# A change to a kernel

A Trainium2 kernel in raw Bass. Each change is traced through the code before it is run; then its result is given, and at the end why.

## The inputs

From the reference program:

~~~python
kernel_name = 'mk_perceiver_d2_seqx_r8_5d47d2'
~~~

The reference program's inputs, by name, type and shape:

~~~text
x: float32 [2, 128, 256]
ctx_2048: float32 [2, 2048, 256]
itok_BxS_0_1023: int32 [2, 128]
L0_xattn_W_kvc: float32 [256, 64]
L0_xattn_W_dq: float32 [256, 96]
L0_xattn_W_uq: float32 [96, 2048]
L0_xattn_W_qr: float32 [96, 1024]
L0_xattn_W_uk: float32 [64, 2048]
L0_xattn_W_kr: float32 [64, 64]
L0_xattn_W_uv: float32 [64, 2048]
L0_xattn_W_o: float32 [2048, 256]
L0_attn_W_in: float32 [1024, 256]
L0_attn_conv_w: float32 [512, 4]
L0_attn_conv_b: float32 [512]
L0_attn_W_x: float32 [160, 512]
L0_attn_W_dt: float32 [512, 128]
L0_attn_b_dt: float32 [512]
L0_attn_A_log: float32 [512, 16]
L0_attn_Dp: float32 [512]
L0_attn_W_out: float32 [256, 512]
L0_ffn_W1: float32 [1024, 256]
L0_ffn_W2: float32 [256, 1024]
L1_xattn_Wq: float32 [256, 256]
L1_xattn_bq: float32 [256]
L1_xattn_Wkv: float32 [256, 512]
L1_xattn_bkv: float32 [512]
L1_xattn_Wp: float32 [256, 256]
L1_xattn_bp: float32 [256]
L1_attn_weight_qkv: float32 [768, 256]
L1_attn_weight_out: float32 [256, 256]
L1_ffn_router_weight: float32 [8, 256]
L1_ffn_sh_gate: float32 [1024, 256]
L1_ffn_sh_up: float32 [1024, 256]
L1_ffn_sh_down: float32 [256, 1024]
L1_ffn_r_gate: float32 [128, 256]
L1_ffn_r_up: float32 [128, 256]
L1_ffn_r_down: float32 [256, 128]
~~~

## The kernel

This version passes the check below. Parts that the changes do not touch are left out, as marked.

~~~python
from contextlib import ExitStack
import concourse.bass as bass
from concourse import mybir
ALU = mybir.AluOpType
ACT = mybir.ActivationFunctionType
AX = mybir.AxisListType
F32 = mybir.dt.float32
BF16 = mybir.dt.bfloat16
F16 = mybir.dt.float16
U8 = mybir.dt.uint8
I32 = mybir.dt.int32
P = 128
B, L, D = 2, 128, 256
T = B * L
CH = D // P
NKEY = 2048
KEYS = B * NKEY
# ... lines 18 to 20 left out
H = 16
HD, KVC, QC, R = 128, 64, 96, 64
# ... lines 23 to 25 left out
NG = T // GQ
GB = NG // B
# ... lines 28 to 30 left out
DI, DS, DC, DR = 512, 16, 4, 128
ET = DI // P
# ... lines 33 to 38 left out
CK = 512
CT = CK // P
NC = KEYS // CK
KT = KEYS // P
# ... lines 43 to 46 left out
W0A = H * QC + H * KVC + D + R
W0Q = CH * QC + CH * 2 * R + H * R
W0B = H * KVC + H * D
W1 = CH * 2 * DI + ET * (DR + S3) + DI + ET * D + ET * (DC + 3 + DS) + CH * 2 * D + D + CH
# ... lines 51 to 53 left out
KT_AT = 25880
VT_AT = KT_AT + KEYS
# ... lines 56 to 62 stand in the diff
    return sum(on_vector(k // 4, k % 4) for k in range(n + 1))
class Chain:
    def __init__(self, engine, semaphore):
        self.engine, self.semaphore, self.n, self.off = engine, semaphore, 0, 0
# ... lines 67 to 70 left out
def perceiver_kernel(nc, x_d, seg_d, segrep_d, ctx_d, ctxT_d, rope_d, cst_d, w0a_d, w0q_d, w0b_d, w1_d, w2_d, w3_d, fill_d, out_d):
    with ExitStack() as ctx:
        def sb(name, shape, dt=F32):
            return ctx.enter_context(nc.sbuf_tensor(name, shape, dt))
        def sem(name):
            return ctx.enter_context(nc.semaphore(name))
        def dram(name, shape, dt):
            return nc.dram_tensor(name, shape, dt).ap()
        ps = ctx.enter_context(nc.psum_tensor("ps", [P, 8, 512], F32))
# ... lines 80 to 82 left out
        hmask = cst[:, 275:283]
# ... lines 84 to 95 left out
        w1 = sb("w1", [P, W1])
# ... lines 97 to 99 left out
        def phase(start=0):
            at[0] = start
        def take(shape, dt=F32, rows=P):
            n = 1
            for s in shape:
                n *= s
            words = n if dt in (F32, I32) else (n + 1) // 2 if dt in (BF16, F16) else n // 4
            a = arena[0:rows, at[0]:at[0] + words]
            at[0] += words
            assert at[0] <= ARENA, (at[0], ARENA)
            if dt != F32:
                a = a.bitcast(dt)
            if len(shape) > 1:
                names = "abcd"[:len(shape)]
                a = a.rearrange(f"p ({' '.join(names)}) -> p {' '.join(names)}",
                                **{k: s for k, s in zip(names[1:], shape[1:])})
            return a
# ... lines 117 to 121 left out
        w_kcat = w0q[:, CH * QC:CH * (QC + 2 * R)].rearrange("p (c n) -> p c n", c=CH)
# ... lines 123 to 157 left out
        mT = take([B * CH])
        assert at[0] <= VT_AT
        phase(g_at)
        pT = take([NG, P])
        phase(r_at)
        oT = take([PAIRS, T])
        phase(gT_at)
        kvg = take([NG, KVC])
        phase()
        krow = take([B, WIN, 2 * KVC])
        assert at[0] <= W0A
        phase(qall_at)
        w_vo = take([PAIRS, D])
        taken = [0]
        def part(n):
            taken[0] += n
            return w1[:, taken[0] - n:taken[0]]
# ... lines 175 to 177 left out
        w_out = part(ET * D).rearrange("p (c n) -> p c n", c=ET)
        conv_at = taken[0]
# ... lines 180 to 185 stand in the diff
        phase()
        xpad = take([ET, B, LP])
        zT = take([ET * T])
        acc = take([ET, T])
        th = take([ET * T])
        xc = take([ET * T])
        dtT = take([T])
        bcT = take([T], rows=S3)
# ... lines 194 to 199 left out
        hc = take([2, ET, T])
# ... lines 201 to 208 left out
        ksc = take([NC * CT * H])
# ... lines 210 to 215 left out
        phase(KT_AT)
        kT = take([CH, KEYS], BF16)
        vT_at = at[0]
        assert vT_at == VT_AT
        vT = take([CH, KEYS])
        vmx = take([CH, NC + 1])
# ... lines 222 to 229 stand in the diff
        hq = take([FT, T])
        aT = take([FT, T])
        assert at[0] <= w2_at
        phase()
        s_sb = [take([KEYS]), arena[:, w2_at:w2_at + KEYS], w1[:, 0:KEYS]]
        p8 = take([2, KEYS * 2], U8)
        ksb = [take([KEYS]), take([KEYS])][::-1]
# ... lines 237 to 245 left out
        assert cx_at == w2_at + KEYS
        w3_at = cx_at
        phase(w3_at)
# ... lines 249 to 255 left out
        qz = [take([H // 2, T], BF16)]
# ... lines 257 to 267 left out
        qT2 = take([CH, T], BF16)
# ... lines 269 to 272 left out
        phase(ptr_at)
        qint = take([B, D], BF16)
        phase()
# ... lines 276 to 292 left out
        ga = take([2, T])
        hT = take([FT + 1, T])
        assert at[0] <= 2 * KEYS
        pe_step = sem("pe_step")
        (QLAT, WABS, MLAT, LAST_TAPS, DLAT, DLIN0, DLIN1, DBC, B_ROWS, Q_PS0, Q_PS1, Q_TR0, Q_TR1, ON_TR0, ON_TR1, VALUE0_MADE, Q_MADE,
         KEYS_MADE, VALUES_MADE, OA_TR0, OA_TR1, LOGITS) = range(1, 23)
        added_out = sem("added_out")
        MIX_OUT, FF_OUT, X_OUT, SA_OUT = range(0, 4 * B, B)
        ld_seg = sem("ld_seg")
# ... lines 302 to 310 left out
        kc_sb = sem("kc_sb")
# ... lines 312 to 317 stand in the diff
        dbx_ready = sem("dbx_ready")
        hc_made = sem("hc_made")
# ... lines 320 to 325 left out
        skip_read = sem("skip_read")
# ... lines 327 to 337 left out
        qT_sb = sem("qT_sb")
# ... lines 339 to 344 stand in the diff
        st_bc = sem("st_bc")
# ... lines 346 to 359 left out
        hc_used = [sem(f"hc_used{k}") for k in range(2)]
        th_done = sem("th_done")
        delta_ready = sem("delta_ready")
# ... lines 363 to 366 left out
        bk3_ready = sem("bk3_ready")
# ... lines 368 to 388 left out
        wvo_sb = sem("wvo_sb")
        pt_tr = sem("pt_tr")
        pt_sb = sem("pt_sb")
        v_sb = sem("v_sb")
# ... lines 393 to 406 left out
        vr_tr = sem("vr_tr")
# ... lines 408 to 421 left out
        dve_chain = sem("dve_chain")
# ... lines 423 to 426 left out
        sc_ps = sem("sc_ps")
# ... lines 428 to 446 left out
        def bank(k, at_, n, row=0, rows=P):
            return ps[row:row + rows, k, at_:at_ + n]
# ... lines 449 to 452 left out
        def _(sp):
            sp.dma_start(xres[:, :, :], x_d).then_inc(ld_x, 16)
            sp.dma_start(cst[:, :], cst_d).then_inc(ld_cst, 16)
            sp.dma_start(seg_i[:, :], seg_d).then_inc(ld_seg, 16)
            sp.dma_start(w0a[:, 0:HALF_A], w0a_d[:, 0:HALF_A]).then_inc(ld_w0a[0], 16)
            sp.dma_start(w0q[:, :], w0q_d).then_inc(ld_w0q, 16)
            sp.dma_start(w0a[:, HALF_A:W0A], w0a_d[:, HALF_A:W0A]).then_inc(ld_w0a[1], 16)
            sp.dma_start(segg_i[:, :], segrep_d).then_inc(ld_segg, 16)
            sp.wait_ge(got_rope[1], 16)
            columns_d = ctxT_d.rearrange("p (c k) -> p c k", c=CH)
            for b in range(B):
                for c in range(CH):
                    sp.dma_start(vT[:, c, b * NKEY:(b + 1) * NKEY], columns_d[:, c, b * NKEY:(b + 1) * NKEY]).then_inc(ld_cT, 16)
            sp.dma_start(w0b[:, :], w0b_d).then_inc(ld_w0b, 16)
            def key_rows(b):
                sp.wait_ge(kc_sb, 3 * b + 3)
# ... lines 469 to 479 stand in the diff
                    sp.wait_ge(dbx_ready, n - 3)
                sp.dma_start(bcb[:, n % 4, :], bc_scr[n:n + 1, 0, :].partition_broadcast(P).rearrange("p o t -> p (o t)"))\
                  .then_inc(ld_b[n % 4], 16)
            sp.dma_start(w2[:, :], w2_d).then_inc(ld_w2, 16)
            sp.dma_start(arena[:, w3_at:w3_at + w3a], w3_d[:, 0:w3a]).then_inc(ld_w3a, 16)
            sp.wait_ge(dt_sb, 2)
            sp.dma_start(bc_scr.rearrange("s a t -> a s t"), bcT[0:2 * DS, :]).then_inc(st_bc, 16)
            sp.wait_ge(st_bc, 16)
            for n in range(2, DS):
                inputs(n)
            sp.wait_ge(th_done, 2)
            sp.dma_start(p8.rearrange("p a n -> p (a n)").bitcast(F32), fill_d.partition_broadcast(P).rearrange("p o n -> p (o n)"))\
              .then_inc(ld_p8, 16)
            sp.wait_ge(ksT_sb, 1)
            for a in range(2 * CT):
                sp.dma_start(ks_scr.rearrange("h (j a p) -> a h j p", a=2 * CT, p=P)[a], ksT[a * H:(a + 1) * H, :, :])\
                  .then_inc(st_ks, 16)
            sp.wait_ge(st_ks, 16 * 2 * CT)
            def head_scales(h):
# ... lines 499 to 508 stand in the diff
            for b in range(B):
                sp.wait_ge(y_ready, b + 1)
                sp.dma_start(out_d[:, b, :], xres[:, b, :]).then_inc(st_out, 16)
            sp.wait_ge(st_out, 16 * B)
        @block.gpsimd
        def _(pool):
# ... lines 515 to 528 left out
                pool.indirect_dma_start(rrow[:, b, :], None, rope_d, bass.IndirectOffsetOnAxis(ap=idx[:, B + b:B + b + 1], axis=0))\
                    .then_inc(got_rope[b], 16)
# ... lines 531 to 537 stand in the diff
            pool.tensor_tensor(rest3[0:S3, :], b_k[0:S3, :], bk3[0:S3, :], ALU.subtract).then_inc(bk3_part, 1)
            pool.wait_ge(bk3_part, 2)
            pool.tensor_copy(bk3[2 * DS:4 * DS, :], rest3[2 * DS:4 * DS, :]).then_inc(bk3_ready, 1)
# ... lines 541 to 544 left out
            pool.tensor_copy(bk3[4 * DS:S3, :], rest3[4 * DS:S3, :]).then_inc(bk3_ready, 1)
            pool.wait_ge(bk3_ready, 2)
            def scales_of(i):
# ... lines 548 to 555 stand in the diff
                pool.tensor_scalar(diag[:, n, :], ident, conv_w[:, ET - 1, n:n + 1], None, ALU.mult).then_inc(diag_made, 1)
            scales_of(1)
# ... lines 558 to 569 left out
            def input_of(i, s):
                n = 2 * i + s
                pool.wait_ge(ld_b[n % 4], 16 * ((n + 2) // 4))
# ... lines 573 to 593 stand in the diff
                root(3, b)
            pool.memset(neg1024[:, :], -1024.0).then_inc(neg_set, 1)
            def exponent(u):
# ... lines 597 to 601 left out
                pool.tensor_scalar(mx2[:, slot:slot + 1], mx1[:, slot:slot + 1], chunk[3], -1.0, ALU.max, ALU.mult).then_inc(mx_all, 1)
                pool.wait_ge(mx_all, 2 * u + 2)
                pool.tensor_scalar(nb[:, slot:slot + 1], mx2[:, slot:slot + 1], LN255, None, ALU.add).then_inc(nb_ready, 1)
# ... lines 605 to 614 stand in the diff
                if unit == 2:
                    pool.wait_ge(ld_w3a, 16)
                    for c in range(CH):
                        pool.tensor_scalar(w_p[:, c, :], w_p[:, c, :], vsc[:, c:c + 1], None, ALU.mult).then_inc(wp_scaled, 1)
                    for b in range(B):
                        pool.tensor_tensor(xres[:, b, :], xres[:, b, :], b_p[:, :], ALU.add).then_inc(wp_scaled, 1)
                if unit + 2 < H:
                    query_columns(unit + 2)
# ... lines 623 to 627 left out
        def _(act):
            link = Chain(act, act_chain)
            def columns(k, b):
                act.wait_ge(ln_tr, B * k + b + 1)
                act.activation(xnT[:, :, b * L:(b + 1) * L], bank(turned_bank(k, b), 0, T).rearrange("p (c l) -> p c l", c=CH), ACT.Copy)\
# ... lines 633 to 640 left out
            act.activation(w_qall[0:QC, :, KVC:2 * KVC], w_qr[0:QC, :, :], ACT.Copy).then_inc(wq_made, 1)
# ... lines 642 to 644 left out
            act.wait_ge(pe_step, QLAT)
# ... lines 646 to 649 left out
            act.wait_ge(pe_step, WABS)
# ... lines 651 to 677 left out
            def weights_vo(n):
                act.wait_ge(wvo, n + 1)
                act.activation(w_vo[:, 2 * n:2 * n + 2, :], bank(4 + n % 3, 0, 512).rearrange("p (a n) -> p a n", a=2), ACT.Copy)\
                   .then_inc(wvo_sb, 1)
# ... lines 682 to 684 left out
            def mean(b, c):
                act.wait_ge(ld_cT, 16 * B * CH)
                keys = vT[:, c, b * NKEY:(b + 1) * NKEY]
                act.activation(keys, keys, ACT.Copy, accum_out=mT[:, CH * b + c:CH * b + c + 1]).then_inc(means, 1)
# ... lines 689 to 705 left out
                               bank(4 + n % 2, 0, 512).rearrange("k (g p i) -> k g p i", g=8, p=PAIRS), ACT.Copy).then_inc(ot_sb, 1)
            for n in range(2):
# ... lines 708 to 714 stand in the diff
            exponentials(1)
            latent_columns(0)
# ... lines 717 to 721 left out
            def values_of(i, m):
                act.wait_ge(v_ps, 2 * i + 2)
                act.activation(vT[:, m, i * CK:(i + 1) * CK], bank(m, 0, CK), ACT.Identity, bias=b_v[:, m:m + 1])\
                   .then_inc(v_sb, 1)
            tq_f = tq.rearrange("p a b -> p (a b)")
            def integers(i):
                act.wait_ge(k_scaled, i + 1)
                link(act.activation(tq_f, tq_f, ACT.Identity, bias=cst[:, 274:275]))
                if i:
                    act.wait_ge(kt_ps, i)
                act.activation(kint.rearrange("p t d -> p (t d)"), tq_f, ACT.Identity, bias=cst[:, 315:316]).then_inc(kint_ready, 1)
# ... lines 733 to 735 left out
                               ACT.Copy).then_inc(kT_sb, 1)
            integers(0)
# ... lines 738 to 743 stand in the diff
                act.wait_ge(xz, m + 1)
                act.activation(xpad[:, 2 * m:2 * m + 2, :, DC - 1:LP], bank(m, 0, 512)
                               .rearrange("p (t b l) -> p t b l", t=2, b=B), ACT.Copy).then_inc(xz_sb, 1)
                for t in range(2 * m, min(2 * m + 2, ET - 1)):
                    ins = act.activation(acc[:, t, :], bank(m, (t % 2) * T, T), ACT.Identity, bias=conv_b[:, t:t + 1],
                                         scale=conv_w[:, t, DC - 1:DC])
# ... lines 750 to 756 left out
            act.activation(aneg[:, :, :], aneg[:, :, :], ACT.Copy, scale=-1.0).then_inc(aneg_ready, 1)
# ... lines 758 to 760 left out
            act.activation(th[:, 0:512], acc_f[:, 0:512], ACT.Tanh).then_inc(tanh_made, 1)
            act.wait_ge(pe_step, LAST_TAPS)
            link(act.activation(acc[:, ET - 1, :], bank(5, 0, T), ACT.Identity, bias=conv_b[:, ET - 1:ET]))
            act.wait_ge(conv, 2)
            act.activation(th[:, 512:1024], acc_f[:, 512:1024], ACT.Tanh).then_inc(tanh_made, 1)
            gate(1)
            act.wait_ge(xz_sb, 6)
            act.activation(hst[:, 0, :], zT[:, :], ACT.Tanh, scale=0.5).then_inc(tanh_made, 1)
            act.preload_act_table_set("natural_log_exp_and_others")
            for m in range(2):
                act.wait_ge(pe_step, (DLIN0, DLIN1)[m])
# ... lines 772 to 778 left out
            for m in range(2):
                act.activation(th[:, m * 512:(m + 1) * 512], th[:, m * 512:(m + 1) * 512], ACT.Ln, bias=1.0).then_inc(sp_ln, 1)
            act.wait_ge(aneg_ready, 1)
            act.wait_ge(delta_ready, 2)
            def decay(i, s):
                if i:
                    act.wait_ge(h_ready, 2 * i + s - 1)
                for t in range(ET):
                    ins = act.activation(dA[:, s, t, :].rearrange("p (b l) -> p b l", b=B)[:, :, 1:L],
                                         delta[:, t, :].rearrange("p (b l) -> p b l", b=B)[:, :, 1:L], ACT.Exp,
                                         scale=aneg[:, t, 2 * i + s:2 * i + s + 1])
# ... lines 790 to 805 left out
            def rounded(n):
                v = vT[:, n // 2, (n % 2) * KEYS // 2:(n % 2 + 1) * KEYS // 2]
                act.activation(v, v, ACT.Identity, bias=cst[:, 274:275], scale=vrs[:, n // 2:n // 2 + 1]).then_inc(v_round, 1)
# ... lines 809 to 815 left out
            for n in range(4):
                act.wait_ge(ff_q, n + 1)
                act.activation(aT[:, 2 * n:2 * n + 2, :], hq[:, 2 * n:2 * n + 2, :], ACT.Gelu_apprx_tanh, scale=0.1)\
# ... lines 819 to 821 left out
            def value_rows(n):
                m, q = n // 4, n % 4
                act.wait_ge(vr_tr, n + 1)
                act.activation(vrow.rearrange("k p (t n) -> k t p n", n=2 * HW)[:, 8 * q:8 * q + 8, 4 * m:4 * m + 4, :],
                               bank(6 - n % 2, 0, 512).bitcast(BF16).rearrange("k (t p n) -> k t p n", t=8, p=4), ACT.Copy)\
# ... lines 827 to 832 stand in the diff
            columns(3, 1)
            value_rows(1)
            query_columns(0)
            value_rows(2)
            query_columns(1)
            for n in range(3, 8):
                value_rows(n)
            def probabilities(u):
# ... lines 841 to 848 left out
                for k, z in enumerate((zall[:, u:u + 1], zlast[:, 0:1], zlast[:, 1:2])):
                    keys = (slice(0, NKEY), slice(NKEY, NKEY * 3 // 2), slice(NKEY * 3 // 2, KEYS))[k]
                    act.activation(out8[:, keys, 0], s_sb[u % 3][:, keys], ACT.Exp,
# ... lines 852 to 866 left out
            for b in range(B):
                act.wait_ge(pe_step, (ON_TR0, ON_TR1)[b])
# ... lines 869 to 872 left out
            act.wait_ge(pe_step, VALUE0_MADE)
            act.activation(orow[:, 0, :], bank(5, 0, D), ACT.Copy).then_inc(oa_first, 1)
            act.wait_ge(pe_step, Q_MADE)
            act.activation(q1[:, :], bank(2, 0, D), ACT.Copy, scale=HW ** -0.5).then_inc(q1_sb, 1)
# ... lines 877 to 888 left out
            for k in range(FT + 1):
# ... lines 890 to 892 left out
                act.activation(tg[:, k % 2, :], bank(k % 4, 0, T), ACT.Tanh, scale=0.5).then_inc(moe_t, 1)
        @block.vector
        def _(dve):
            link = Chain(dve, dve_chain)
            def normalise(k, arrive=None, apart=False):
                def rows(b):
# ... lines 899 to 901 left out
                for b in range(B):
# ... lines 903 to 910 left out
                    dve.tensor_scalar(ln_ve[:, b:b + 1], ln_mv[:, b, 1:2], EPS, None, ALU.add).then_inc(ln_var, 1)
# ... lines 912 to 945 left out
            for n in range(6):
# ... lines 947 to 960 left out
                dve.tensor_tensor(krow[:, b, 3 * f:3 * f + 3, KVC:2 * KVC], r[:, 0], r[:, 1], ALU.add).then_inc(kr_sb, 1)
            def largest_scores(b):
                s, m = sc[:, b * GB:(b + 1) * GB, :], mx[:, b * GB:(b + 1) * GB]
                dve.wait_ge(sc_ps, 4 * b + 4)
                link(dve.tensor_reduce(m, s, AX.X, ALU.max))
                dve.tensor_tensor(s, s, m.unsqueeze(2).broadcast_to([P, GB, GK1]), ALU.subtract).then_inc(sc_ready, 1)
            def probabilities_of(b):
# ... lines 968 to 971 left out
                dve.tensor_tensor(s, s, m.unsqueeze(2).broadcast_to([P, GB, GK1]), ALU.mult).then_inc(probs, 1)
            for n in range(8):
                dve.wait_ge(scored, n + 1)
                dve.tensor_tensor(sc[:, 4 * n:4 * n + 4, 1:GK1], bank(n % 2, 0, 4 * GK).rearrange("p (g k) -> p g k", g=4),
                                  mask[:, 4 * n:4 * n + 4, 1:GK1], ALU.add).then_inc(sc_ps, 1)
# ... lines 977 to 984 left out
            def key_maxima(i):
                dve.wait_ge(k_ps, i + 1)
                if i:
                    dve.wait_ge(ksc_made, i)
                dve.tensor_reduce(kmx[:, :], raw_keys(i), AX.X, ALU.max, apply_absolute_value=True).then_inc(kmx_made, 1)
            def scaled_keys(i):
                dve.wait_ge(ksc_made, i + 1)
                link(dve.reciprocal(krs[:, :], ksc[:, i * CT * H:(i + 1) * CT * H]))
                if i:
                    dve.wait_ge(kint_ready, i)
# ... lines 995 to 1006 stand in the diff
                    ins.then_inc(mla_done, 1)
# ... lines 1008 to 1013 left out
            key_maxima(1)
            scaled_keys(1)
            def largest(i):
                dve.wait_ge(v_sb, 2 * i + 2)
                dve.tensor_reduce(vmx[:, :, i:i + 1], vT[:, :, i * CK:(i + 1) * CK], AX.X, ALU.max,
                                  apply_absolute_value=True).then_inc(vmx_made, 1)
            for m in range(2):
# ... lines 1021 to 1023 left out
                for n in range(DC - 1):
                    for t in range(2 * m, min(2 * m + 2, ET - 1)):
                        a = acc[:, t, :].rearrange("p (b l) -> p b l", b=B)
                        ins = dve.scalar_tensor_tensor(out=a, in0=xpad[:, t, :, n:n + L], scalar=conv_w[:, t, n:n + 1], in1=a,
# ... lines 1028 to 1032 left out
            for m in range(2):
                half_of = slice(m * 512, (m + 1) * 512)
                dve.wait_ge(tanh_made, m + 1)
                dve.scalar_tensor_tensor(out=xc[:, half_of], in0=th[:, half_of], scalar=1.0, in1=acc_f[:, half_of],
                                         op0=ALU.add, op1=ALU.mult).then_inc(xc_ready, 1)
            dve.wait_ge(xc_ready, 2)
            for t in range(ET):
                ins = dve.tensor_scalar(hc[:, 0, t, :], xc[:, t * T:(t + 1) * T], dskip[:, t:t + 1], None, ALU.mult)
            ins.then_inc(skip, 1)
            dve.wait_ge(pe_step, DLAT)
            dve.tensor_copy(dtT[:, :], bank(7, 0, T)).then_inc(dt_sb, 1)
            dve.wait_ge(tanh_made, 3)
            dve.scalar_tensor_tensor(out=zT[:, :], in0=hst[:, 0, :], scalar=1.0, in1=zT[:, :], op0=ALU.add, op1=ALU.mult)\
               .then_inc(z_gate, 1)
            for t in range(ET):
                if t % 2 == 0:
                    dve.wait_ge(dlin_abs, t // 2 + 1)
                ins = dve.tensor_scalar(acc[:, t, :], bank(5 + t // 2, (t % 2) * T, T), b_dt[:, t:t + 1], None, ALU.add)
            ins.then_inc(acc_read, 1)
            dve.wait_ge(pe_step, DBC)
# ... lines 1053 to 1055 left out
            for m in range(2):
                half_of = slice(m * 512, (m + 1) * 512)
                dve.wait_ge(sp_ln, m + 1)
                dve.scalar_tensor_tensor(out=delta_f[:, half_of], in0=acc_f[:, half_of], scalar=0.0, in1=th[:, half_of],
# ... lines 1060 to 1066 stand in the diff
            def first_input(s):
                dve.tensor_tensor(dbx[:, s], u[:, :, :], bank(4, s * T, T).unsqueeze(1).broadcast_to([P, ET, T]), ALU.mult)\
                   .then_inc(dbx_ready, 1)
            def scan(i, s):
                if i:
                    dve.wait_ge(hc_made, 2 * i - 1 + s)
                dve.wait_ge(dA_ready, 2 * i + s + 1)
                dve.wait_ge(dbx_ready, 2 * i + s + 1)
                dve.tensor_tensor_scan(hst[:, s, :], dA[:, s].rearrange("p t n -> p (t n)"),
                                       dbx[:, s].rearrange("p t n -> p (t n)"), 0.0, ALU.mult, ALU.add).then_inc(h_ready, 1)
# ... lines 1077 to 1083 stand in the diff
            first_input(0)
            scan(0, 0)
            first_input(1)
            for i in range(NC):
# ... lines 1088 to 1091 left out
                if i + 2 < NC:
                    key_maxima(i + 2)
                read_out(i, 1)
                if i + 2 < NC:
                    scaled_keys(i + 2)
                largest(i)
            dve.wait_ge(vmx_made, NC)
            link(dve.tensor_reduce(vmx[:, :, NC:NC + 1], vmx[:, :, 0:NC], AX.X, ALU.max))
            link(dve.tensor_scalar(vsc[:, :], vmx[:, :, NC], 1.0 / QMAX, 1e-8, ALU.mult, ALU.max))
            dve.reciprocal(vrs[:, :], vsc[:, :]).then_inc(vsc_ready, 1)
            for n in range(2):
                dve.wait_ge(th_done, n + 1)
                dve.scalar_tensor_tensor(out=acc_f[:, n * 512:(n + 1) * 512], in0=bank(6 + n, 0, 512), scalar=0.5,
                                               in1=zT[:, n * 512:(n + 1) * 512], op0=ALU.mult, op1=ALU.mult).then_inc(gated, 1)
            def integer_values(n):
                half = slice((n % 2) * KEYS // 2, (n % 2 + 1) * KEYS // 2)
                dve.wait_ge(v_round, n + 1)
                dve.tensor_scalar(vqb[:, n // 2, half], vT[:, n // 2, half], MAGIC, QMAX, ALU.subtract, ALU.min).then_inc(vq_ready, 1)
            integer_values(0)
            def mixed(b):
                dve.wait_ge(added_out, MIX_OUT + b + 1)
                dve.tensor_tensor(xres[:, b, :], bank(2 + b, 0, D), xres[:, b, :], ALU.add).then_inc(res_added, 1)
# ... lines 1114 to 1123 left out
            def clipped_values(m):
                dve.wait_ge(vq_ready, 2 * m + 2)
                dve.tensor_scalar(vqb[:, m, :], vqb[:, m, :], -QMAX, None, ALU.max).then_inc(vq_clip, 1)
            clipped_values(0)
            clipped_values(1)
            def fed(b):
                dve.wait_ge(added_out, FF_OUT + b + 1)
                dve.tensor_tensor(xres[:, b, :], bank(4 + b, 0, D), xres[:, b, :], ALU.add).then_inc(res_added, 1)
                dve.wait_ge(res_added, B + b + 1)
            normalise(3, fed, apart=True)
            def integer_queries(b):
                dve.wait_ge(pe_step, (Q_PS0, Q_PS1)[b])
# ... lines 1136 to 1138 left out
                link(dve.tensor_scalar(s, m, HW ** -0.5 / QMAX, 1e-8, ALU.mult, ALU.max))
                link(dve.reciprocal(r, s))
                link(dve.scalar_tensor_tensor(out=q, in0=q_ps, scalar=HW ** -0.5, in1=r.unsqueeze(2).broadcast_to([P, H, HW]),
                                              op0=ALU.mult, op1=ALU.mult))
                link(dve.tensor_scalar(q, q, MAGIC, MAGIC + QMAX, ALU.add, ALU.min))
# ... lines 1144 to 1146 left out
                integer_queries(b)
            dve.wait_ge(qint_ready, B)
# ... lines 1149 to 1154 stand in the diff
                        dve.wait_ge(ld_ks[h % 2], 16 * (h // 2) + 16)
                dve.wait_ge(s_ps, 4 * u + c + 1)
                keys = slice(c * 1024, (c + 1) * 1024)
                dve.tensor_tensor_reduce(s_sb[slot][:, keys], ps[:, 2 * (c % 2):2 * (c % 2) + 2, :].rearrange("p a n -> p (a n)"),
                                         ksb[h % 2][:, keys], qsc[:, b * H + h:b * H + h + 1], -3.0e38, ALU.mult, ALU.max,
                                         mxs[:, slot, c:c + 1]).then_inc(s_read, 1)
            def columns16(u, c):
# ... lines 1162 to 1165 left out
                dve.tensor_scalar(ptr[:, c, :], bank(4 + n % 3, 0, 512).bitcast(F16), -1024.0, None, ALU.add).then_inc(ptr_sb[0], 1)
# ... lines 1167 to 1185 left out
            for b in range(B):
                ins = dve.tensor_tensor(onrm[:, b, :].rearrange("q (h d) -> q h d", d=HW),
                                        bank(7, 0, 512).rearrange("q (h b d) -> q b h d", h=H, b=B)[:, b],
                                        rz.rearrange("q (h b) -> q b h", b=B)[:, b].unsqueeze(2).broadcast_to([P, H, HW]), ALU.mult).then_inc(on_rows, 1)
# ... lines 1190 to 1201 left out
            dve.tensor_tensor(s2[:, :, :], s2[:, :, :], m2.unsqueeze(1).broadcast_to([P, 2, H]), ALU.subtract).then_inc(e2_arg, 1)
# ... lines 1203 to 1214 left out
            dve.tensor_tensor(orow[:, 1, :], pv2[:, 0, :], pv2[:, 1, :], ALU.add).then_inc(oa_rows, 1)
# ... lines 1216 to 1229 left out
            for k, m in enumerate((FT, *range(FT))):
# ... lines 1231 to 1233 left out
                dve.scalar_tensor_tensor(out=hT[:, m, :], in0=ga[:, k % 2, :], scalar=0.5, in1=bank(k % 4, T, T),
                                         op0=ALU.mult, op1=ALU.mult).then_inc(moe_h, 1)
# ... lines 1236 to 1240 left out
            for b in range(B):
                dve.wait_ge(moe_out, b + 1)
                dve.tensor_tensor(xres[:, b, :], bank(5 - b, 0, D), xres[:, b, :], ALU.add).then_inc(y_ready, 1)
        @block.tensor
        def _(pe):
            def awake(n, idle=3):
                for _ in range(n):
                    pe.matmul(bank(idle, 0, 512), identb[:, :], identb[:, :].unsqueeze(1).broadcast_to([P, 4, P]), start=True, stop=True)
# ... lines 1249 to 1318 left out
            def scores_of(b):
                pe.wait_ge(kt_sb, 3 * b + 3)
                for n in range(4 * b, 4 * b + 4):
                    if n >= 2:
                        pe.wait_ge(sc_ps, n - 1)
# ... lines 1324 to 1329 left out
            def weights_vo(n):
                if n == 3:
                    pe.wait_ge(wvo_sb, 1)
# ... lines 1333 to 1344 left out
            def weighted_latents(n):
                pe.wait_ge(pt_sb, 2 * n + 2)
                pe.wait_ge(kvm_ready, n // 2 + 1)
# ... lines 1348 to 1355 left out
            def attended(b):
                pe.wait_ge(ot_sb, 2 * b + 2)
                for p in range(PAIRS):
                    mm = pe.matmul(bank(b, 0, D), oT[:, p, b * L:(b + 1) * L], w_vo[:, p, :],
# ... lines 1360 to 1375 left out
            weights_vo(3)
# ... lines 1377 to 1385 stand in the diff
            prob_columns(3)
            def keys(i):
                if i > 1:
                    pe.wait_ge(k_scaled, i)
                k_at = 2 if i else 6
                for a in range(2):
                    pe.matmul(bank(k_at + a, 0, 2 * D), selb[0:S3, 0:1].broadcast_to([S3, P]),
                              bk3[0:S3, :].unsqueeze(1).broadcast_to([S3, 2, D]),
                              start=True, stop=False, skip_group_check=True)
                    for t in range(2):
                        for c in range(CH):
                            k = (2 * a + t) * P
                            mm = pe.matmul(bank(k_at + a, t * D, D), vT[:, c, i * CK + k:i * CK + k + P], w_kv[:, c, 0:D],
                                           start=False, stop=(c == CH - 1), skip_group_check=True)
                mm.then_inc(k_ps, 1)
            def values_of(i, m):
                if i:
                    pe.wait_ge(v_sb, 2 * i + m - 1)
# ... lines 1404 to 1407 left out
            def key_columns(i):
# ... lines 1409 to 1411 left out
                for c in range(CH):
                    for t in range(CT):
# ... lines 1414 to 1428 stand in the diff
            weighted_latents(3)
# ... lines 1430 to 1432 left out
            keys(1)
# ... lines 1434 to 1439 stand in the diff
                        mm = pe.matmul(bank(at, t * T, T), w_in[:, c, (2 * m + t) * P:(2 * m + t + 1) * P], xnT[:, c, :],
# ... lines 1441 to 1448 left out
            for n in range(DC):
                mm = pe.matmul(bank(5, 0, T), diag[:, n, :], xpad[:, ET - 1, :, n:n + L], start=(n == 0), stop=(n == DC - 1))
# ... lines 1451 to 1477 left out
            for n in range(2):
                mm = pe.matmul(bank(6 + n, 0, 512), ident, hc[:, 0].rearrange("p t n -> p (t n)")[:, n * 512:(n + 1) * 512],
                               start=True, stop=True)
            mm.then_inc(skip_read, 1)
            def read_rows(i):
                if i:
                    pe.wait_ge(hc_made, 2 * i)
                for s in range(2):
                    n = DS + 2 * i + s
# ... lines 1487 to 1500 stand in the diff
            for i in range(NC - 1):
                if i == 0:
                    pe.wait_ge(dbx_ready, 2)
# ... lines 1504 to 1512 stand in the diff
            pe.wait_ge(kT_sb, NC)
# ... lines 1514 to 1522 stand in the diff
                          start=False, stop=True, skip_group_check=True).then_inc(th_done, 1)
            pe.wait_ge(k_scaled, NC)
            for b in range(B):
                for t in range(ET):
                    if b == 0:
                        pe.wait_ge(gated, t // 2 + 1)
                    mm = pe.matmul(bank(2 + b, 0, D), acc[:, t, b * L:(b + 1) * L], w_out[:, t, :],
                                   start=(t == 0), stop=(t == ET - 1))
                mm.then_inc(added_out, 1)
            awake(6, 1)
            columns(2, 0)
            awake(5, 1)
# ... lines 1535 to 1537 left out
            pe.wait_ge(v_sb, 2 * NC)
# ... lines 1539 to 1562 left out
            def value_rows(n):
                m, q = n // 4, n % 4
                pe.wait_ge(vq_clip, m + 1)
                if n >= 2:
                    pe.wait_ge(vr_sb, n - 1)
                else:
                    pe.wait_ge(res_added, B + n + 1)
                for t in range(8):
                    k = (8 * q + t - t % 2) * P + t % 2
                    mm = pe.transpose(bank(6 - n % 2, 0, 512).bitcast(BF16)[:, t * P:(t + 1) * P], vqb[:, m, k:k + 2 * P - 1:2],
                                      identb[:, :])
                mm.then_inc(vr_tr, 1)
            def query_columns(b):
                pe.wait_ge(qint_ready, b + 1)
                for c in range(CH):
                    mm = pe.transpose(bank((4, 7)[b], 0, L).bitcast(BF16)[:, c * P:(c + 1) * P], qint[:, b, c * P:(c + 1) * P],
                                      identb[:, :])
                mm.then_inc(pe_step, 1)
            columns(3, 0)
            value_rows(0)
# ... lines 1583 to 1596 stand in the diff
                    k = c * 1024 + m * 512
                    mm = pe.matmul(bank(2 * (c % 2) + m, 0, 512), qz[h // 8][:, h % 8, b * L:(b + 1) * L], kT[:, h // 8, k:k + 512],
# ... lines 1599 to 1605 left out
            def turned_over(u, c):
                if c == 0:
                    pe.wait_ge(p_ready, u + 1)
                elif u == LAST and c > 1:
# ... lines 1610 to 1756 left out
def kernel(**inputs):
# ... lines 1758 to 1761 left out
    def rows(w, n=P):
# ... lines 1763 to 1790 left out
    w1 = np.concatenate([
# ... lines 1792 to 1823 left out
~~~

## The check

Each version is built for the chip and then run in the instruction-level simulator with its race detector on. The run must end, and the outputs must be finite and agree with the reference within bounds. A version can fail by a data race, a semaphore race, a deadlock, NaN or inf, wrong values, a read of memory that it has not written, or a refusal by the build. The simulator fills memory that was never written with NaN and refuses most reads of bytes that still belong to an earlier tile.

## Change 1, to the kernel above

~~~diff
--- before.py
+++ after.py
@@ -56,7 +56,6 @@
 HALF_A = H // 2 * (QC + KVC)
 UNITS = B * H
 LAST = UNITS - 1
-SUMS_PE = (0, 2, 4, 6)
 def on_vector(u, c):
     return c == 0 or u == LAST - 1 or (u == LAST and c < 3)
 def on_vector_until(n):
@@ -180,6 +179,7 @@
         conv_w = part(ET * DC).rearrange("p (t k) -> p t k", t=ET)
         conv_b, b_dt, dskip = part(ET), part(ET), part(ET)
         a_log = part(ET * DS).rearrange("p (t s) -> p t s", t=ET)
+        kv_at = taken[0]
         w_kv = part(CH * 2 * D).rearrange("p (c n) -> p c n", c=CH)
         b_k, b_v = part(D), part(CH)
         assert taken[0] == W1
@@ -222,8 +222,7 @@
         vsc = sb("vsc", [P, CH])
         vrs = take([CH])
         ksT = take([NC // 2, P])
-        phase(2 * KEYS)
-        vqb = take([CH, KEYS], BF16)
+        vqb = w1[:, 0:KEYS].bitcast(BF16).rearrange("p (c k) -> p c k", c=CH)
         w_f1 = w2[:, 0:CH * FF].rearrange("p (c n) -> p c n", c=CH)
         w_f2 = w2[:, CH * FF:CH * FF + FT * D].rearrange("p (c n) -> p c n", c=FT)
         phase()
@@ -312,6 +311,7 @@
         st_kv = sem("st_kv")
         ld_kvg = sem("ld_kvg")
         ld_w1 = sem("ld_w1")
+        ld_wkv = sem("ld_wkv")
         kvm_ready = sem("kvm_ready")
         mla_done = sem("mla_done")
         mla_out = sem("mla_out")
@@ -339,6 +339,7 @@
         wp_scaled = sem("wp_scaled")
         oa_first = sem("oa_first")
         qz_pool = sem("qz_pool")
+        q_first = sem("q_first")
         s_read = sem("s_read")
         ld_w2 = sem("ld_w2")
         dt_sb = sem("dt_sb")
@@ -469,11 +470,12 @@
                 sp.dma_start(kv_scr[b * L:(b + 1) * L, :, :], krow[:, b, :, 0:KVC]).then_inc(st_kv, 16)
             key_rows(0)
             key_rows(1)
+            sp.dma_start(w1[:, kv_at:W1], w1_d[:, kv_at:W1]).then_inc(ld_wkv, 16)
             sp.wait_ge(st_kv, 32)
             for j in range(WIN):
                 sp.dma_start(kvg[1 + j * GQ:1 + (j + 1) * GQ, :, :], kv_scr[:, j, :].rearrange("(g i) k -> i g k", i=GQ))\
                   .then_inc(ld_kvg, 16)
-            sp.dma_start(w1[:, :], w1_d).then_inc(ld_w1, 16)
+            sp.dma_start(w1[:, 0:kv_at], w1_d[:, 0:kv_at]).then_inc(ld_w1, 16)
             sp.wait_ge(mla_done, 1)
             def inputs(n):
                 if n >= 6:
@@ -499,10 +501,9 @@
                 sp.dma_start(ksb[h % 2], ks_scr[h:h + 1, :].partition_broadcast(P).rearrange("p o k -> p (o k)"))\
                   .then_inc(ld_ks[h % 2], 16)
             head_scales(0)
+            head_scales(1)
             sp.wait_ge(vq_ready, 4)
             sp.dma_start(w3b, w3_d[:, w3a:W3]).then_inc(ld_w3b, 16)
-            sp.wait_ge(vr_tr, 8)
-            head_scales(1)
             for h in range(2, H):
                 sp.wait_ge(s_read, 8 * (h - 2) + 8)
                 head_scales(h)
@@ -531,7 +532,7 @@
             for b in range(B):
                 pool.wait_ge(got_rows[b], 16)
                 pool.wait_ge(got_rope[b], 16)
-            pool.wait_ge(ld_w1, 16)
+            pool.wait_ge(ld_wkv, 16)
             pool.wait_ge(scored, 8)
             pool.tensor_copy(bk3[0:S3, :], b_k[0:S3, :]).then_inc(bk3_part, 1)
             pool.wait_ge(bk3_part, 1)
@@ -548,8 +549,8 @@
                 pool.wait_ge(kmx_made, i + 1)
                 pool.tensor_scalar(ksc[:, i * CT * H:(i + 1) * CT * H], kmx[:, :], 1.0 / QMAX, 1e-8, ALU.mult, ALU.max)\
                     .then_inc(ksc_made, 1)
+            scales_of(0)
             root(1, 0)
-            scales_of(0)
             root(1, 1)
             pool.wait_ge(conv_half, 1)
             for n in range(DC):
@@ -573,21 +574,12 @@
                 pool.wait_ge(h_ready, 2 * i)
                 pool.tensor_tensor(dbx[:, s], u[:, :, :], bcb[:, n % 4, :].unsqueeze(1).broadcast_to([P, ET, T]), ALU.mult)\
                     .then_inc(dbx_ready, 1)
-            def sum_of(i):
-                pool.wait_ge(hc_made, 2 * i + 2)
-                pool.wait_ge(hc_used[1], i + 1)
-                pool.tensor_tensor(th[:, :], th[:, :],
-                                   hc[:, 1].rearrange("p t n -> p (t n)"), ALU.add).then_inc(hc_used[1], 1)
-            pool.wait_ge(delta_ready, 2)
-            pool.memset(th[:, :], 0.0).then_inc(hc_used[1], 1)
             pool.wait_ge(u_ready, 1)
             for i in range(NC - 1):
                 input_of(i + 1, 0)
                 if i + 2 < NC:
                     scales_of(i + 2)
                 input_of(i + 1, 1)
-                if i not in SUMS_PE:
-                    sum_of(i)
             for b in range(B):
                 root(2, b)
             for b in range(B):
@@ -605,10 +597,7 @@
             def query_columns(h):
                 pool.tensor_scalar(qz[h // 8][:, h % 8, :], qT2[:, h // 8, :], hmask[:, h % 8:h % 8 + 1], None, ALU.mult)\
                     .then_inc(qz_pool, 1)
-            for b in range(B):
-                pool.wait_ge(qT_sb, b + 1)
-                pool.tensor_scalar(qz[0][:, 0, b * L:(b + 1) * L], qT2[:, 0, b * L:(b + 1) * L], hmask[:, 0:1], None, ALU.mult)\
-                    .then_inc(qz_pool, 1)
+            pool.wait_ge(qT_sb, B)
             query_columns(1)
             for unit in range(UNITS):
                 exponent(unit)
@@ -708,7 +697,7 @@
                 prob_columns(n)
             act.wait_ge(pe_step, MLAT)
             for b in range(B):
-                act.activation(kvg[0:1, b * GB:(b + 1) * GB, :], bank(7, b * KVC, KVC, 0, 1).unsqueeze(1)
+                act.activation(kvg[0:1, b * GB:(b + 1) * GB, :], bank(1, b * KVC, KVC, 0, 1).unsqueeze(1)
                                .broadcast_to([1, GB, KVC]), ACT.Copy, scale=1.0 / NKEY).then_inc(kvm_ready, 1)
             for n in range(2, 4):
                 prob_columns(n)
@@ -738,6 +727,7 @@
             columns(1, 0)
             columns(1, 1)
             key_columns(0)
+            act.wait_ge(ld_wkv, 16)
             act.wait_ge(ld_w1, 16)
             act.wait_ge(conv_half, 1)
             def inner(m):
@@ -827,6 +817,8 @@
                    .then_inc(vr_sb, 1)
             def query_columns(b):
                 act.wait_ge(pe_step, (Q_TR0, Q_TR1)[b])
+                act.activation(qz[0][:, 0, b * L:(b + 1) * L], bank((4, 7)[b], 0, L // 2).bitcast(BF16), ACT.Identity,
+                               scale=hmask[:, 0:1]).then_inc(q_first, 1)
                 act.activation(qT2[:, :, b * L:(b + 1) * L], bank((4, 7)[b], 0, L).bitcast(BF16).rearrange("r (c q) -> r c q", c=CH),
                                ACT.Copy).then_inc(qT_sb, 1)
             value_rows(0)
@@ -995,12 +987,12 @@
                 dve.tensor_tensor(tq[:, :, :], raw_keys(i), krs.unsqueeze(2).broadcast_to([P, CT * H, HW]), ALU.mult).then_inc(k_scaled, 1)
             def attended(b):
                 if b == 0:
+                    key_maxima(0)
+                    scaled_keys(0)
+                else:
                     dve.wait_ge(ld_w1, 16)
                     taps = w1[:, conv_at:conv_at + ET * DC + ET]
                     dve.tensor_scalar(taps, taps, 0.5, None, ALU.mult).then_inc(conv_half, 1)
-                else:
-                    key_maxima(0)
-                    scaled_keys(0)
                 dve.wait_ge(mla_out, b + 1)
                 ins = dve.tensor_tensor(xres[:, b, :], bank(b, 0, D), xres[:, b, :], ALU.add)
                 if b == B - 1:
@@ -1060,7 +1052,6 @@
                                          op0=ALU.max, op1=ALU.add).then_inc(delta_ready, 1)
             dve.wait_ge(delta_ready, 2)
             dve.tensor_tensor(u_f, delta_f, xc[:, :], ALU.mult).then_inc(u_ready, 1)
-            dve.wait_ge(skip_read, 1)
             dve.wait_ge(z_gate, 1)
             dve.wait_ge(u_ready, 1)
             dve.wait_ge(pe_step, B_ROWS)
@@ -1077,7 +1068,9 @@
             def read_out(i, s):
                 dve.wait_ge(h_ready, 2 * i + s + 1)
                 if i:
-                    dve.wait_ge(hc_used[s], i + s)
+                    dve.wait_ge(hc_used[s], i)
+                elif s == 0:
+                    dve.wait_ge(skip_read, 1)
                 dve.wait_ge(c_ps, i + 1)
                 dve.tensor_tensor(hc[:, s], hst[:, s, :].rearrange("p (t n) -> p t n", t=ET),
                                   bank(5, s * T, T).unsqueeze(1).broadcast_to([P, ET, T]), ALU.mult).then_inc(hc_made, 1)
@@ -1149,6 +1142,8 @@
             def maxima(u, c):
                 h, b, slot = u // B, u % B, u % 3
                 if c == 0:
+                    if u == 2:
+                        dve.wait_ge(vr_tr, 8)
                     if u >= 3:
                         dve.wait_ge(p_ready, u - 2)
                     if b == 0:
@@ -1377,9 +1372,10 @@
             prob_columns(0)
             prob_columns(1)
             pe.wait_ge(means, B * CH)
+            pe.wait_ge(sc_ps, 8)
             for b in range(B):
                 for c in range(CH):
-                    mm = pe.matmul(bank(7, b * KVC, KVC, 0, 1), mT[:, CH * b + c:CH * b + c + 1], w_kcat[:, c, 0:KVC],
+                    mm = pe.matmul(bank(1, b * KVC, KVC, 0, 1), mT[:, CH * b + c:CH * b + c + 1], w_kcat[:, c, 0:KVC],
                                    start=(c == 0), stop=(c == CH - 1))
             mm.then_inc(pe_step, 1)
             prob_columns(2)
@@ -1414,15 +1410,14 @@
                         mm = pe.transpose(bank(4, 0, 512).bitcast(BF16)[:, (c * CT + t) * P:(c * CT + t + 1) * P],
                                           kint[:, t, c * P:(c + 1) * P], identb[:, :])
                 mm.then_inc(kt_ps, 1)
+            pe.wait_ge(wvo_sb, 3)
+            pe.wait_ge(bk3_ready, 2)
+            pe.wait_ge(ld_wkv, 16)
+            keys(0)
             pe.wait_ge(ld_kvg, 16 * WIN)
             weighted_latents(0)
             weighted_latents(1)
             attended(0)
-            pe.wait_ge(wvo_sb, 3)
-            pe.wait_ge(kvm_ready, B)
-            pe.wait_ge(bk3_ready, 2)
-            pe.wait_ge(ld_w1, 16)
-            keys(0)
             for n in range(4, 8):
                 prob_columns(n)
             weighted_latents(2)
@@ -1434,6 +1429,7 @@
             columns(1, 1)
             key_columns(0)
             pe.wait_ge(ln_cols, 2 * B)
+            pe.wait_ge(ld_w1, 16)
             def into_inner(m, at):
                 for t in range(2):
                     for c in range(CH):
@@ -1487,14 +1483,13 @@
                     mm = pe.matmul(bank(5, s * T, T), selb[0:S3, n:n + 1].broadcast_to([S3, P]), c3[0:S3, :],
                                    start=True, stop=True)
                 mm.then_inc(c_ps, 1)
-            def sum_of(i, s, rows):
+            def sum_of(i, s):
                 pe.wait_ge(hc_made, 2 * i + s + 1)
+                rows = hc[:, s].rearrange("p t n -> p (t n)")
                 for n in range(2):
                     mm = pe.matmul(bank(6 + n, 0, 512), ident, rows[:, n * 512:(n + 1) * 512],
                                    start=False, stop=True, skip_group_check=True)
                 return mm
-            def first_sum(i):
-                sum_of(i, 0, hc[:, 0].rearrange("p t n -> p (t n)")).then_inc(hc_used[0], 1)
             keys(2)
             pe.wait_ge(c3_ready, 2)
             read_rows(0)
@@ -1504,9 +1499,8 @@
                 key_columns(i + 1)
                 values_of(i + 1, 0)
                 values_of(i + 1, 1)
-                first_sum(i)
-                if i in SUMS_PE:
-                    sum_of(i, 1, hc[:, 1].rearrange("p t n -> p (t n)")).then_inc(hc_used[1], 1)
+                sum_of(i, 0).then_inc(hc_used[0], 1)
+                sum_of(i, 1).then_inc(hc_used[1], 1)
                 read_rows(i + 1)
                 if i + 3 < NC:
                     keys(i + 3)
@@ -1514,9 +1508,9 @@
             for j in range(NC // 2):
                 mm = pe.transpose(bank(4, j * P, P), ksc[:, j * P:(j + 1) * P], ident)
             mm.then_inc(ks_ps, 1)
-            pe.wait_ge(hc_used[1], NC)
-            sum_of(NC - 2, 1, th)
-            first_sum(NC - 1)
+            pe.wait_ge(v_sb, CH * NC)
+            awake(18, 1)
+            sum_of(NC - 1, 0)
             pe.wait_ge(hc_made, 2 * NC)
             for n in range(2):
                 pe.matmul(bank(6 + n, 0, 512), ident, hc[:, 1].rearrange("p t n -> p (t n)")[:, n * 512:(n + 1) * 512],
@@ -1583,14 +1577,16 @@
             queries(0)
             value_rows(1)
             columns(3, 1)
-            awake(2, 0)
+            value_rows(2)
+            query_columns(0)
             queries(1)
-            query_columns(0)
-            value_rows(2)
             def scores(u, c):
                 h, b, n = u // B, u % B, 4 * u + c
                 if c == 0:
-                    pe.wait_ge(qz_pool, u + 1 if h == 0 else h + 2)
+                    if h == 0:
+                        pe.wait_ge(q_first, u + 1)
+                    else:
+                        pe.wait_ge(qz_pool, h)
                 if n >= 2:
                     pe.wait_ge(s_read, n - 1)
                 for m in range(2):
~~~

### Trace

1. Hunks in order.
- `SUMS_PE` goes.
- `kv_at` marks where `w_kv` starts in `w1`.
- `vqb` moves from arena 2*KEYS to `w1[:, 0:KEYS]` as bf16.
- New semaphores `ld_wkv` and `q_first`.
- The load of `w1` is split in two.
- `head_scales(1)` goes before the `vq_ready` wait, and its `vr_tr` wait is dropped.
- Pool: waits on `ld_wkv`, runs `scales_of(0)` before `root(1, 0)`, loses `sum_of`, the memset of `th` and the h=0 writes of `qz[0]`.
- ACT: mean latents are read from bank 1, a wait on `ld_wkv` is added, and `qz[0]` is written for h=0 under `q_first`.
- DVE: `attended` swaps its branches, the `skip_read` wait moves into `read_out`, `hc_used` counts lose the `+ s`, and `maxima` waits `vr_tr` 8 at u=2.
- PE: the mean latents go to bank 1 after `sc_ps` 8, `keys(0)` moves up, a wait on `ld_w1` precedes `into_inner`, both sums run on PE, `awake(18, 1)` is added, `value_rows(2)`, `query_columns(0)` and `queries(1)` change order, and the `scores` waits change.

2. Size and life of `vqb`. CH*KEYS = 8192 bf16 = 4096 words, the whole of `w1[:, 0:4096]`. Half m=0 is words 0..2047 and m=1 is 2048..4095. If S3 is 96, `w_out` lies at 3456..4479, so of the `integer_values` calls only `integer_values(3)` (3072..4095) touches it. Does that come after PE's reads of `w_out`? `integer_values(0)` touches only `w_in`, long since read. The calls for n=1..3 are in left-out lines, so this is not settled here. The later overlap with `s_sb[2]` is closed by `dve.wait_ge(vr_tr, 8)`: slot 2 is first written at u=2.

3. `head_scales(1)` writes `ksb[1]`, arena 8192..12287. Before it SP has passed `th_done` 2 and `ksT_sb` 1. The second `th_done` comes from PE's last matmul over `hc`, which follows `hc_made` 16, so the scans and read-outs are over. `vqb` no longer lives there. For h=1 DVE waits `ld_ks[1]` 16. No clash is visible.

4. Split load. PE's `keys(0)` reads `w_kv` after `ld_wkv`, and Pool reads `b_k` after `ld_wkv`. DVE waits `ld_w1` in `attended(1)` before the taps, ACT waits both, and PE waits `ld_w1` before `w_in`. Pool's `diag` follows `conv_half`, hence `ld_w1`. Each printed reader has its wait.

5. Mean latents in bank 1. Score banks are `n % 2`; `sc_ps` 8 says DVE has read all eight. The next printed writer of bank 1 is `attended(1)`, behind `weighted_latents(2)`, which waits `kvm_ready` 2. The banks of `prob_columns` are left out. `keys(0)` uses banks 6 and 7: bank 6 is cleared by `wvo_sb` 3, and bank 7 no longer carries the means.

6. Could the early key work lock up? DVE `attended(0)` waits `k_ps` 1, then `ksc_made` 1. PE's `keys(0)` needs `wvo_sb`, `bk3_ready` and `ld_wkv`, none of which depends on `mla_out`. Pool runs `scales_of(0)` before `root(1, 0)`, and the root needs DVE's variance made after `attended(0)`. The swapped Pool order matches the swapped DVE order, so there is no cycle.

7. Sums. At i=0, `read_out(0, 0)` waits `skip_read` and `read_out(0, 1)` waits nothing extra, as `hc[1]` is fresh. At i=3 each waits `hc_used[s]` 3, given by PE's sums for i=0..2. At i=7 it waits 7, given by the loop over 0..6. PE then adds `sum_of(7, 0)` after `hc_made` 15 and the last after 16. The initial memset increment went together with the `+ s`, so the counts agree. `awake(18, 1)` writes bank 1 after `v_sb` 16, when ACT has read all value banks.

8. `qz` counts. `query_columns(1)` on Pool gives `qz_pool` 1 and `scores` at h=1 waits 1; h=0 waits `q_first` u+1. The ACT source is 64 words of PSUM viewed as 128 bf16, the c=0 transpose; PSUM reads of any dtype are allowed and `hmask[:, 0:1]` is a legal per-partition scale.

9. PE order near the queries. Old: `queries(0)`, `value_rows(1)`, `columns(3, 1)`, `awake`, `queries(1)`, `query_columns(0)`, `value_rows(2)`. New: `queries(0)`, `value_rows(1)`, `columns(3, 1)`, `value_rows(2)`, `query_columns(0)`, `queries(1)`. Do the shared step counts follow? `query_columns` ends in `mm.then_inc(pe_step, 1)`, and `queries` is signalled on the same semaphore, as DVE's `dve.wait_ge(pe_step, (Q_PS0, Q_PS1)[b])` shows. The names come from `range(1, 23)`: QLAT 1, WABS 2, MLAT 3, LAST_TAPS 4, DLAT 5, DLIN0 6, DLIN1 7, DBC 8, B_ROWS 9, Q_PS0 10, Q_PS1 11, Q_TR0 12, Q_TR1 13. No hunk reorders that tuple.

10. Running it. `queries(0)` makes `pe_step` 10. DVE runs `integer_queries(0)` and raises `qint_ready` to 1. PE's `query_columns(0)` waits for that, transposes into bank 4 and makes `pe_step` 11. DVE's `integer_queries(1)` waits for Q_PS1 = 11, so it is released by the transposes of batch 0. `queries(1)` is only then being issued, and its completion makes 12. DVE reads `q_ps` of batch 1 while PE is writing it or before it does.

11. Does another line order that pair? The printed body of `integer_queries` has only the chained links and the `pe_step` wait; two or three lines are left out, but the wait plainly meant to guard the read is the displaced one. ACT's wait for Q_TR0 = 12 is merely late: it is met after `queries(1)`, so its bank 4 read is safe. No cycle arises, since `queries(1)` does not need `qint_ready` 2.

12. Kind of fault. All increments of `pe_step` come from PE in program order, and matmuls complete in that order, so the wait is met by one definite increment; it is simply the wrong one. What stays unordered is TensorE's write and VectorE's read of one PSUM bank. The Trainium skill's PSUM page names that pairing in the same bank and quadrant as a collision, with no arbitration by the hardware. Wrong query integers would follow, but the race is met first.

13. Weighing. The swapped `queries(1)` and `query_columns(0)` against the unchanged order Q_PS1, Q_TR0 is the strong finding and holds on every schedule. The overlap of `vqb` with `w_out` is only possible, resting on unseen lines. The forecast is a data race on the PSUM bank of the second batch's queries.

Verdict before the run: it fails with a data race (chance of passing: 4 in 100).

### Result

The version failed with a data race.

~~~text
PsumBankConflict: PSUM bank conflict (core 0): DVE READ(ps) and the earlier PE WRITE(ps) both use PSUM bank 3, partitions 0-31, and nothing orders them: the earlier instruction is PE instruction #693 and engine DVE is only synchronized with PE instructions through #691.
Prior Instruction I-3281 :  PE Matmult out=[dt.float32@ps_set+1536:[[4096, 128], [1, 256]]] in=[dt.float32@arena_set+21336:[[40400, 128], [1, 256]], dt.float32@xnT_set+384:[[512, 128], [1, 128]]] start_tensor_calc=False stop_tensor_calc=True tile_size=(128, 128) tile_position=(0, 0)  update:S[pe_step]++1
Current Instruction I-1818 : DVE TensorReduce wait:S[pe_step]>=11 out=[dt.float32@arena_set+528:[[40400, 128], [1, 16]]] in=[dt.float32@ps_set+1536:[[4096, 128], [16, 16], [1, 16]]] op=AluOpType.max axis=AxisListType.X apply_absolute_value=True  update:S[dve_chain]++1
~~~

## Trying a fix

Steps 9 to 12 found it. PE #693, the last `queries(1)` matmul, writes bank 3 and makes `pe_step` 12; DVE's TensorReduce waits for 11, which `query_columns(0)` gives at #691. The names must follow the new PE order: moving Q_TR0 before Q_PS1 supplies 12 to DVE and 11 to ACT, keeping the reorder.

~~~diff
--- before.py
+++ after.py
@@ -294,5 +294,5 @@
         assert at[0] <= 2 * KEYS
         pe_step = sem("pe_step")
-        (QLAT, WABS, MLAT, LAST_TAPS, DLAT, DLIN0, DLIN1, DBC, B_ROWS, Q_PS0, Q_PS1, Q_TR0, Q_TR1, ON_TR0, ON_TR1, VALUE0_MADE, Q_MADE,
+        (QLAT, WABS, MLAT, LAST_TAPS, DLAT, DLIN0, DLIN1, DBC, B_ROWS, Q_PS0, Q_TR0, Q_PS1, Q_TR1, ON_TR0, ON_TR1, VALUE0_MADE, Q_MADE,
          KEYS_MADE, VALUES_MADE, OA_TR0, OA_TR1, LOGITS) = range(1, 23)
         added_out = sem("added_out")
~~~

DVE's read of bank 3 then follows the last `queries(1)` matmul, and ACT's read of bank 4 follows the transposes of batch 0. All other steps keep their numbers. `query_columns(0)` needs only `qint_ready` 1, so no cycle arises. The remaining risk is a later fault that the stop hid: the weaker `q_first` gate of `scores`, or reuse of the bytes of `vqb` and `ksb[1]`. The count repair itself looks certain. Chance of passing: 80 in 100.

The patched version passed the check.

The run confirms that the renumbered tuple removes the race and that no fault hidden behind it shows under this check; the patched version was not run on a chip. The patch cures the fault: both waits now name their own producers. It adds no wait and gives up no part of the change. The `q_first` gate, the byte reuse and the other hunks ran only together, so none is proven alone.

## Why change 1 failed

A wait for at least a count is met by whichever increment reaches that count, so each name over `range(1, 23)` stands for its own step only while the names follow the order in which PE gives the increments. Before the change they did: `queries(1)` came ahead of `query_columns(0)`. The Trainium skill's PSUM page says that a TensorE write against a VectorE read in one bank and quadrant at the same time raises an error and can return wrong data, so a run on the chip could fail too.

The trace in hindsight. The forecast was right. Steps 9 and 10 decided it by setting PE's order against the tuple. The body of `queries` is left out, so step 9 inferred its increment from DVE's wait; the message settles that. Step 11 could not see all of `integer_queries`, and its count of two or three left-out lines is too low: three stand before the printed links, and the increment of `qint_ready` lies in the left-out lines after them. The message settles that nothing there orders the pair. Step 2's doubt over `vqb` and `w_out` rested on left-out lines. The repair leaves those lines unchanged and the patched version passes, so the simulator found no fault there; the order itself remains unprinted. Steps 5 and 6 also leaned on left-out banks and the body of `root`.

To carry over. When producers that share one counting semaphore are reordered on an engine, number their increments in the new order and compare each named wait value with it, since a stale value can be met by the wrong producer.
